# A change to a kernel

A Trainium2 kernel in raw Bass. Each change is traced through the code before it is run; then its result is given, and at the end why.

## The inputs

From the reference program:

~~~python
kernel_name = 'mk_adj_resnorm_d4_adj_r2_343e44'
~~~

The reference program's inputs, by name, type and shape:

~~~text
x: float32 [32, 256, 384]
adj: bool [32, 256, 256]
L0_gnn_W: float32 [12, 384, 32]
L0_gnn_b: float32 [32]
L0_gnn_w_src: float32 [12, 32, 1]
L0_gnn_w_dst: float32 [12, 32, 1]
L0_gnn_H_w: float32 [384, 384]
L0_gnn_H_b: float32 [384]
L1_gnn_Wq: float32 [384, 384]
L1_gnn_bq: float32 [384]
L1_gnn_Wk: float32 [384, 384]
L1_gnn_bk: float32 [384]
L1_gnn_Wv: float32 [384, 384]
L1_gnn_bv: float32 [384]
L1_gnn_Wf: float32 [384, 384]
L1_gnn_bf: float32 [384]
L2_gnn_W: float32 [12, 384, 32]
L2_gnn_b: float32 [32]
L2_gnn_w_src: float32 [12, 32, 1]
L2_gnn_w_dst: float32 [12, 32, 1]
L2_gnn_H_w: float32 [384, 384]
L2_gnn_H_b: float32 [384]
L3_gnn_W: float32 [12, 384, 32]
L3_gnn_b: float32 [32]
L3_gnn_w_src: float32 [12, 32, 1]
L3_gnn_w_dst: float32 [12, 32, 1]
L3_gnn_H_w: float32 [384, 384]
L3_gnn_H_b: float32 [384]
~~~

## The kernel

This version passes the check below. Parts that the changes do not touch are left out, as marked.

~~~python
import concourse.bass as bass
from concourse import mybir
from contextlib import ExitStack
P = 128
WSCALE = 64.0
EPS = 1e-5
NEG = 9.0e15
class Graph:
    def __init__(self, pairs, layer, half, parity):
        self.pairs, self.layer, self.half, self.p = pairs, layer, half, parity
        self.s = half * 2 + parity
    def moved(self, halves, parity):
        half, layer = self.half + halves, self.layer
# ... lines 14 to 20 left out
    def prev(self):
        return self.moved(0, 0) if self.p == 1 else self.moved(-1, 1)
# ... lines 23 to 30 left out
class Signal:
    def __init__(self, sem, graphs, layers, per=1):
        self.sem, self.graphs, self.layers, self.per = sem, graphs, layers, per
    def at(self, graph, k=None):
        base = sum(self.per * self.graphs for layer in self.layers if layer < graph.layer)
        if graph.layer not in self.layers:
            return base
        value = graph.s * self.per + (base + (self.per if k is None else k))
        return max(value, 0) if isinstance(value, int) else value
class ParitySignal:
    def __init__(self, sems, graphs):
        self.sems, self.graphs = sems, graphs
    def of(self, graph):
        return self.sems[graph.p]
    def at(self, graph):
        if graph.layer < 0:
            return 0
        return graph.half * 16 + (graph.layer * 16 * (self.graphs // 2) + 16)
def residual_graph_layers(nc, a, out):
    f32, f16, bf16, u8 = mybir.dt.float32, mybir.dt.float16, mybir.dt.bfloat16, mybir.dt.uint8
    ALU, ACT, AX = mybir.AluOpType, mybir.ActivationFunctionType, mybir.AxisListType
    B, N, C = a["x"].shape
    NT, KC = N // P, C // P
    HEADS = 12
    E = C // HEADS
# ... lines 56 to 58 left out
    DH = C // MH
    DV = DH + 1
    LAYERS, ATT = 4, 1
    GATS = tuple(layer for layer in range(LAYERS) if layer != ATT)
    NW = 4
    BANK = 512
    x_dram = a["x"].rearrange("b (t p) c -> b p t c", p=P)
# ... lines 66 to 78 stand in the diff
        x_hi = sb("x_hi", [P, 2, KC, N], f16)
        x_lo = sb("x_lo", [P, 2, KC, N], f16)
        w_stage = sb("w_stage", [P, 2, KC, C])
        w_hi = sb("w_hi", [P, 4, KC, C], f16)
        w_lo = sb("w_lo", [P, 4, KC, C], f16)
        ident = sb("ident", [P, P])
        ident_bf = sb("ident_bf", [P, P], bf16)
        head_of = sb("head_of", [P, KC, HEADS])
        part_of = sb("part_of", [64, HEADS])
        pick_head = sb("pick_head", [64, HEADS, P], f16)
# ... lines 89 to 95 stand in the diff
        pick_row = sb("pick_row", [4, 2, P], f16)
        bias_col = sb("bias_col", [P, 2, KC])
        minus_half = sb("minus_half", [P, NT])
        w_scale_col = sb("w_scale_col", [P, NT, HEADS, 1])
        one = sb("one", [P, KC, 1])
        minus_one = sb("minus_one", [P, NT])
        eps_whole = sb("eps_whole", [P, NT])
        eps_half = sb("eps_half", [P, NT])
# ... lines 104 to 112 stand in the diff
        D = sb("D", [P, NT, HEADS])
        b_node = sb("b_node", [P, 2, NT, HEADS])
        neg_adj = sb("neg_adj", [P, 2, NT, N], f16)
# ... lines 116 to 125 left out
        buf_a = sb("buf_a", [P, NW * NT * N // 2])
        buf_b = sb("buf_b", [P, 2, 2 * NT * HEADS * EV])
        buf_c = sb("buf_c", [P, 2 * NT * C])
        buf_d = sb("buf_d", [P, 2 * NT * C])
        buf_e = sb("buf_e", [P, NT * HEADS * EV])
        buf_f = sb("buf_f", [P, NT * C])
# ... lines 132 to 137 stand in the diff
        t_flat = ps_t[:, :, :].rearrange("p t c -> p (t c)")
        tr_ps = t_flat[:, 0:KC * N].rearrange("p (k n) -> p k n", k=KC)
        x_loaded = ParitySignal([sem("x_loaded0"), sem("x_loaded1")], B)
        res_loaded = ParitySignal([sem("res_loaded0"), sem("res_loaded1")], B)
        mask_loaded = ParitySignal([sem("mask_loaded0"), sem("mask_loaded1")], B)
        saved = ParitySignal([sem("saved0"), sem("saved1")], B)
        xt_ready = Signal(sem("xt_ready"), B, range(LAYERS))
        hi_ready = Signal(sem("hi_ready"), B, range(LAYERS))
        lo_ready = Signal(sem("lo_ready"), B, range(LAYERS))
        y_ready = Signal(sem("y_ready"), B, range(LAYERS))
        stats_ready = Signal(sem("stats_ready"), B, range(LAYERS))
        mv_ready = Signal(sem("mv_ready"), B, range(LAYERS))
        veps_ready = Signal(sem("veps_ready"), B, range(LAYERS))
        rstd_ready = Signal(sem("rstd_ready"), B, range(LAYERS))
        mr_ready = Signal(sem("mr_ready"), B, range(LAYERS))
        shift_ready = Signal(sem("shift_ready"), B, range(LAYERS))
        normed = Signal(sem("normed"), B, range(LAYERS), 2)
# ... lines 155 to 163 left out
        def split_product(dst, lhs_hi, lhs_lo, w, more):
            for k in range(KC):
                nc.tensor.matmul(dst, lhs_hi(k), w_hi[:, w, k, :], start=(k == 0), stop=False)
                nc.tensor.matmul(dst, lhs_hi(k), w_lo[:, w, k, :], start=False, stop=False)
                last = nc.tensor.matmul(dst, lhs_lo(k), w_hi[:, w, k, :], start=False,
                                        stop=(k == KC - 1 and not more))
            return last
        def add_bias(dst, layer, which, **kw):
            return nc.tensor.matmul(dst, pick_row[:, which, :], bias_row[:, layer % 2, :], start=False, stop=True, **kw)
        def project(slot, hi, lo, layer, tile=None, bias=None):
            for t in range(NT) if tile is None else (tile,):
                last = split_product(ps_h[:, t, 0:C], lambda k: hi[:, k, t * P:(t + 1) * P],
                                     lambda k: lo[:, k, t * P:(t + 1) * P], slot, bias is not None)
                if bias is not None:
                    last = add_bias(ps_h[:, t, 0:C], layer, bias)
# ... lines 179 to 197 left out
        def normalise_factors(graph, eps):
            nc.gpsimd.wait_ge(mv_ready.sem, mv_ready.at(graph))
            nc.gpsimd.tensor_tensor(var_eps[:, :], mean_var[:, :, 1], eps, ALU.add).then_inc(veps_ready.sem, 1)
# ... lines 201 to 204 left out
            nc.gpsimd.tensor_tensor(mean_rstd[:, :], mean_var[:, :, 0], rstd[:, :], ALU.mult)\
                .then_inc(mr_ready.sem, 1)
            nc.gpsimd.wait_ge(mr_ready.sem, mr_ready.at(graph))
            nc.gpsimd.tensor_tensor(shift[:, :], mean_rstd[:, :], minus_one[:, :], ALU.mult)\
                .then_inc(shift_ready.sem, 1)
        def normalise_apply(graph):
            nc.scalar.wait_ge(shift_ready.sem, shift_ready.at(graph))
            nc.scalar.wait_ge(saved.of(graph), saved.at(graph.before()))
            for t in range(NT):
                nc.scalar.activation(x_out[:, graph.p, t, :], y[:, t, :], ACT.Identity, bias=shift[:, t:t + 1],
                                     scale=rstd[:, t:t + 1]).then_inc(normed.sem, 1)
        w_att = buf_a[:, :].bitcast(f16).rearrange("p (i t n) -> p i t n", i=NW, t=NT)
# ... lines 217 to 220 left out
        z = buf_d[:, 0:NT * C].rearrange("p (t h e) -> p t h e", t=NT, h=HEADS)
        z_flat = buf_d[:, 0:NT * C].rearrange("p (t c) -> p t c", t=NT)
        z_exp = buf_d[:, NT * C:2 * NT * C].rearrange("p (t c) -> p t c", t=NT)
        th = buf_e[:, 0:NT * C].rearrange("p (t c) -> p t c", t=NT)
# ... lines 225 to 228 left out
        sd_ps = t_flat[:, 0:NT * 2 * HEADS].rearrange("p (t c) -> p t c", t=NT)
        sT_ps = t_flat[0:HEADS, N:2 * N]
        dT_ps = t_flat[0:HEADS, 2 * N:3 * N]
# ... lines 232 to 235 left out
        hb_ready = Signal(sem("hb_ready"), B, GATS)
        tht_sb_ready = Signal(sem("tht_sb_ready"), B, GATS)
        sd_ps_ready = Signal(sem("sd_ps_ready"), B, GATS)
# ... lines 239 to 245 stand in the diff
        parts_ready = Signal(sem("parts_ready"), B, GATS)
        above_ready = Signal(sem("above_ready"), B, GATS)
        v_scaled = Signal(sem("v_scaled"), B, GATS)
# ... lines 249 to 267 left out
        over_ready = Signal(sem("over_ready"), B, GATS, len(OFFLOADED))
        w_offloaded = Signal(sem("w_offloaded"), B, GATS, len(OFFLOADED))
        summed = Signal(sem("summed"), B, GATS, HEADS)
# ... lines 271 to 277 stand in the diff
        def wait_weights(eng, g, h):
            if h in OFFLOADED:
# ... lines 280 to 289 left out
        probsT = [buf_b[:, 1, V_WORDS:V_WORDS + NT * N].bitcast(f16).rearrange("p (r t q) -> p r t q", r=2, t=NT),
                  neg_adj[:, :, :, :]]
        qT = [buf_c[:, q * NT * C:(q + 1) * NT * C].bitcast(f16).rearrange("p (r k n) -> p r k n", r=2, k=KC)
              for q in range(2)]
        kT = [b.bitcast(f16).rearrange("p (r k n) -> p r k n", r=2, k=KC)
              for b in (h_sb[:, :, :, :].rearrange("p t h e -> p (t h e)")[:, 0:NT * C], buf_d[:, 0:NT * C])]
        att = buf_e[:, 0:NT * C].rearrange("p (t h e) -> p t h e", t=NT, h=MH)
        att_flat = buf_e[:, 0:NT * C].rearrange("p (t c) -> p t c", t=NT)
        att_parts = buf_g[:, 0:NT * C].bitcast(f16).rearrange("p (i k n) -> p i k n", i=2, k=KC)
        att_hi, att_lo = att_parts[:, 0], att_parts[:, 1]
        neg_mask = [buf_f[:, 0:NT * N // 2].bitcast(bf16).rearrange("p (t k) -> p t k", t=NT),
                    buf_d[:, NT * C:NT * C + NT * N // 2].bitcast(bf16).rearrange("p (t k) -> p t k", t=NT)]
        qk_raw = buf_b[:, 0, V_WORDS:V_WORDS + KC * N].rearrange("p (k n) -> p k n", k=KC)
        qk_ps = ps_h[:, :, :].rearrange("p t c -> p (t c)")[:, 0:KC * N].rearrange("p (k n) -> p k n", k=KC)
# ... lines 304 to 342 left out
        def split_weights_hi(act, layer, which):
            i = order.index((layer, which))
            act.wait_ge(w_loaded[i % 2], 16 * (i // 2 + 1))
            nc.scalar.activation(w_hi[:, slot_of[layer, which]], w_stage[:, i % 2], ACT.Copy, scale=WSCALE)\
                .then_inc(w_hi_ready, 1)
        def split_weights_lo(dve, layer, which):
            i = order.index((layer, which))
            dve.wait_ge(w_hi_ready, i + 1)
            nc.vector.scalar_tensor_tensor(w_lo[:, slot_of[layer, which]], w_stage[:, i % 2], WSCALE,
                                           w_hi[:, slot_of[layer, which]], op0=ALU.mult, op1=ALU.subtract)\
# ... lines 353 to 360 left out
        def load_rows(sp, layer):
            if layer > 0:
                sp.wait_ge(rows_ready, layer)
            for i, r in enumerate(rows_of(layer)):
                for q in range(2):
                    row = 2 * i + q
                    sp.dma_start(row_in[row:row + 1, :].rearrange("o (h e) -> o h e", e=r.shape[-1]), r)\
# ... lines 368 to 374 left out
        def prepare_rows(dve, layer):
            def chain(ins):
                count["prep"] += 1
# ... lines 378 to 383 stand in the diff
            chain(nc.vector.scalar_tensor_tensor(bias_row[:, layer % 2], row_hi[:, :], row_pq[:, 1:2],
                                                 row_in[:, :], op0=ALU.mult, op1=ALU.add))
            if layer == ATT:
                last = nc.vector.tensor_scalar(bias_col[:, 0, :], bias_col[:, 0, :], 1.0 / DH ** 0.5, None, ALU.mult)
            else:
                for i in range(2):
                    w = w_score[:, i, :].rearrange("p (k o) -> p k o", o=1).to_broadcast([P, KC, HEADS])
                    last = nc.vector.tensor_tensor(score_mat[:, layer % 2, :, i * HEADS:(i + 1) * HEADS],
                                                   head_of[:, :, :], w, ALU.mult)
# ... lines 393 to 397 left out
        def load_x(sp, g):
            if g.layer > 0 and isinstance(g.half, int) and g.half < 2:
# ... lines 400 to 414 stand in the diff
        START = graph(0, 0, 0)
        END = graph(LAYERS - 1, B // 2 - 1, 1)
        def exists(g):
            return 0 <= g.layer < LAYERS
# ... lines 419 to 422 left out
        def prepares_next(g):
            return g.is_number(3) and g.layer + 1 < LAYERS
# ... lines 425 to 434 left out
        with nc.Block() as block:
            @block.sync
            def _(sp):
# ... lines 438 to 443 left out
                sp.dma_start(row_pq[:, :], a["c_row_pq"]).then_inc(small_loaded, 16)
# ... lines 445 to 451 left out
            def _(pool):
# ... lines 453 to 459 left out
                nc.gpsimd.memset(s_parts[:, :, :], 0.0).then_inc(const_ready, 1)
                pool.wait_ge(const_ready, 1)
            @block.vector
            def _(dve):
# ... lines 464 to 467 left out
                src = row_pq[:, 2:4].rearrange("p (w o) -> p w o", o=1).to_broadcast([4, 2, P])
                nc.vector.tensor_copy(pick_row[:, :, :], src)
                src = part_of[:, :].rearrange("p (h o) -> p h o", o=1).to_broadcast([64, HEADS, P])
                nc.vector.tensor_copy(pick_head[:, :, :], src).then_inc(pick_ready, 1)
# ... lines 472 to 474 left out
        with nc.Block() as block:
            @block.sync
            def _(sp):
# ... lines 478 to 495 left out
                sp.wait_ge(saved.of(END.prev()), saved.at(END.prev()))
                sp.wait_ge(saved.of(END), saved.at(END))
            @block.tensor
            def _(pe):
                def transpose_x(g):
                    pe.wait_ge(x_loaded.of(g), x_loaded.at(g))
                    transpose_tiles(x_in[:, g.p]).then_inc(xt_ready.sem, 1)
                def values(g, t):
                    if t == 0:
                        pe.wait_ge(lo_ready.sem, lo_ready.at(g))
                        pe.wait_ge(gate_t_ready.sem, gate_t_ready.at(g.prev()))
# ... lines 507 to 540 left out
                def broadcast_s(g, j):
                    if j == 0:
                        pe.wait_ge(parts_ready.sem, parts_ready.at(g))
                    if j < 2:
                        wait_all_weights(pe, g.prev())
# ... lines 546 to 622 left out
                def score(g, h):
# ... lines 624 to 629 left out
                    for t in range(NT):
                        dst = ps_b[:, h % 2, t * N:(t + 1) * N]
# ... lines 632 to 643 left out
                def attend(g, h):
                    pe.wait_ge(pt_lo_ready.sem, pt_lo_ready.at(g, h + 1))
                    if h == 0:
                        pe.wait_ge(v_ready.sem, v_ready.at(g))
                        pe.wait_ge(att_ready.sem, att_ready.at(g.prev()))
# ... lines 649 to 659 left out
                def project_out(g, t):
                    if t == 0:
                        pe.wait_ge(attlo_ready.sem, attlo_ready.at(g))
                    project(slot_of[ATT, WF], att_hi, att_lo, g.layer, t, bias=1).then_inc(out_ready.sem, 1)
                def att_step(g):
                    n, b, ahead = g.next(), g.prev(), g.next().next()
                    for h in range(MH):
                        transpose_probs(g, h)
                        if h == 0:
                            pe.wait_ge(lo_ready.sem, lo_ready.at(n))
                            pe.wait_ge(y_ready.sem, y_ready.at(b.prev()))
# ... lines 671 to 729 left out
                def att_to_gat(g):
                    n, b, ahead = g.next(), g.prev(), g.next().next()
                    for h in range(MH):
                        transpose_probs(g, h)
                        if h == 0:
                            pe.wait_ge(y_ready.sem, y_ready.at(b.prev()))
# ... lines 736 to 775 left out
            def _(act):
                def load_mask(g):
# ... lines 778 to 781 left out
                    src = adjT_dram if is_gat(g) else adj_dram
                    act.dma_start(mask[:, g.p], src[g.s]).then_inc(mask_loaded.of(g), 16)
                def split_hi(g):
# ... lines 785 to 790 left out
                    nc.scalar.activation(x_hi[:, g.p], tr_ps, ACT.Copy).then_inc(hi_ready.sem, 1)
                def tanh_h(g):
                    act.wait_ge(h_ready.sem, h_ready.at(g))
                    nc.scalar.activation(th, ps_h[:, :, 0:C], ACT.Tanh, scale=1.0 / WSCALE).then_inc(th_ready.sem, 1)
                def keep_thT(g):
                    act.wait_ge(tht_ready.sem, tht_ready.at(g))
                    nc.scalar.activation(thT, tr_ps, ACT.Copy).then_inc(tht_sb_ready.sem, 1)
                def keep_h(g):
                    act.wait_ge(hb_ready.sem, hb_ready.at(g))
                    act.wait_ge(vals_ready.sem, vals_ready.at(g.prev()))
                    act.wait_ge(gvals_ready.sem, gvals_ready.at(g.prev()))
                    src = ps_h[:, :, 0:C].rearrange("p t (h e) -> p t h e", e=E)
                    nc.scalar.activation(h_sb[:, :, :, 0:E], src, ACT.Copy)\
                        .then_inc(h_sb_ready.sem, 1)
                def exp_gd(g):
                    act.wait_ge(relative_ready.sem, relative_ready.at(g))
                    nc.scalar.activation(D[:, :, :], below[:, :, :], ACT.Exp, scale=-0.2)
                    nc.scalar.activation(G[:, :, :], below[:, :, :], ACT.Exp, scale=-0.8)
                    nc.scalar.activation(b_node[:, g.p], above[:, :, :], ACT.Exp, scale=-0.8).then_inc(gd_ready.sem, 1)
                def negate_adj(g):
                    act.wait_ge(mask_loaded.of(g), mask_loaded.at(g))
                    nc.scalar.activation(neg_adj[:, g.p], mask[:, g.p], ACT.Copy, scale=-1.0)\
                        .then_inc(neg_adj_ready.sem, 1)
                def keep_vals_hi(g):
                    act.wait_ge(v_scaled.sem, v_scaled.at(g))
                    nc.scalar.activation(vals[g.p][:, 0, :, :, 0:EV], h_sb[:, :, :, :], ACT.Copy)\
                        .then_inc(vals_hi.sem, 1)
                def keep_gvals_hi(g):
                    act.wait_ge(gv_scaled.sem, gv_scaled.at(g))
                    nc.scalar.activation(vals[g.p][:, 0, :, :, EV:2 * EV], gvals, ACT.Copy).then_inc(gvals_hi.sem, 1)
                def gate_tanh(g):
                    act.wait_ge(gate_ps_ready.sem, gate_ps_ready.at(g))
                    act.wait_ge(gated_ready.sem, gated_ready.at(g.before()))
                    nc.scalar.activation(gate4[:, g.p], ps_h[:, :, 0:C], ACT.Tanh, scale=0.5 / WSCALE)\
                        .then_inc(gate_t_ready.sem, 1)
                def gate_scale(g):
                    act.wait_ge(gate_t_ready.sem, gate_t_ready.at(g))
                    nc.scalar.activation(gate4[:, g.p], gate4[:, g.p], ACT.Copy, scale=0.25, bias=0.25)\
                        .then_inc(gate_ready.sem, 1)
# ... lines 830 to 836 stand in the diff
                    if h == OFFLOADED[0]:
                        act.wait_ge(w_offloaded.sem, w_offloaded.at(g.prev()))
                    else:
# ... lines 840 to 846 stand in the diff
                        .then_inc(over_ready.sem, 1)
                def gat_step(g):
                    n, b, ahead = g.next(), g.prev(), g.next().next()
                    if exists(n):
# ... lines 851 to 857 left out
                    if exists(n):
# ... lines 859 to 863 left out
                    if exists(n):
                        exp_gd(n)
                        gate_tanh(n)
                    if exists(ahead):
                        split_hi(ahead)
                    if exists(n):
# ... lines 870 to 875 stand in the diff
                    act.wait_ge(q_ps_ready.sem, q_ps_ready.at(g))
                    act.wait_ge(k_split.sem, k_split.at(g.prev()))
                    for e in range(KC):
                        last = nc.scalar.activation(qk_raw[:, e, :], qk_ps[:, e, :], ACT.Identity,
                                                    bias=bias_col[:, 0, e:e + 1], scale=1.0 / (WSCALE * DH ** 0.5))
                    last.then_inc(q_ready.sem, 1)
                def keep_v_hi(g):
                    act.wait_ge(v_ps_ready.sem, v_ps_ready.at(g))
                    src = ps_h[:, :, 0:C].rearrange("p t (h e) -> p t h e", e=DH)
                    nc.scalar.activation(v_sb[g.p][:, 0, :, :, 0:DH], src, ACT.Copy, scale=1.0 / WSCALE)\
                        .then_inc(v_hi_ready.sem, 1)
                def exp_scores(g, h):
                    act.wait_ge(max_ready.sem, max_ready.at(g, h + 1))
                    act.wait_ge(pt_ps_ready.sem, pt_ps_ready.at(g, h - 1))
                    for t in range(NT):
                        last = nc.scalar.activation(probs[:, h % 2, t, :], ps_b[:, h % 2, t * N:(t + 1) * N],
                                                    ACT.Exp, bias=row_max[:, h % 2, t:t + 1])
                    last.then_inc(p_ready.sem, 1)
                def keep_probsT_hi(g, h):
                    act.wait_ge(pt_ps_ready.sem, pt_ps_ready.at(g, h + 1))
                    act.wait_ge(att_ps_ready.sem, att_ps_ready.at(g, h - 1))
                    nc.scalar.activation(probsT[h % 2][:, 0].rearrange("p t q -> p (t q)"), ps_b[:, h % 2, :],
                                         ACT.Copy).then_inc(pt_hi_ready.sem, 1)
                def att_split_hi(g):
                    act.wait_ge(attT_ready.sem, attT_ready.at(g))
                    act.wait_ge(out_ready.sem, out_ready.at(g.prev()))
                    nc.scalar.activation(att_hi[:, :, :], tr_ps, ACT.Copy).then_inc(atthi_ready.sem, 1)
                def att_step(g):
                    n, b, ahead = g.next(), g.prev(), g.next().next()
# ... lines 905 to 907 left out
                    if is_att(b):
                        normalise_apply(b.prev())
# ... lines 910 to 943 left out
                def gat_to_att(g):
                    n, b, ahead = g.next(), g.prev(), g.next().next()
# ... lines 946 to 952 left out
                    act.wait_ge(rows_ready, ATT + 1)
                    keep_q(n)
# ... lines 955 to 960 stand in the diff
                    n, b, ahead = g.next(), g.prev(), g.next().next()
                    load_mask(n)
                    keep_probsT_hi(g, 0)
                    exp_scores(g, 1)
                    normalise_apply(b.prev())
# ... lines 966 to 990 left out
                for layer in range(LAYERS):
                    if layer == ATT:
# ... lines 993 to 998 stand in the diff
            def _(dve):
                def split_lo(g):
                    dve.wait_ge(hi_ready.sem, hi_ready.at(g))
                    nc.vector.tensor_tensor(x_lo[:, g.p], tr_ps, x_hi[:, g.p], ALU.subtract)\
                        .then_inc(lo_ready.sem, 1)
# ... lines 1004 to 1023 stand in the diff
                    nc.vector.tensor_tensor(above[:, :, :], sd[:, :, 0:HEADS], m, ALU.add).then_inc(above_ready.sem, 1)
                    nc.vector.tensor_tensor(below[:, :, :], m, sd[:, :, HEADS:2 * HEADS], ALU.subtract)
# ... lines 1026 to 1028 left out
                def weights(g, j):
                    if j == 0:
                        dve.wait_ge(mask_loaded.of(g), mask_loaded.at(g))
# ... lines 1032 to 1035 left out
                    for h in (2 * j, 2 * j + 1):
                        if h in OFFLOADED:
                            continue
                        i = h % 2
# ... lines 1040 to 1046 stand in the diff
                    dve.wait_ge(vals_hi.sem, vals_hi.at(g))
                    nc.vector.tensor_tensor(vals[g.p][:, 1, :, :, 0:EV], h_sb[:, :, :, :],
                                            vals[g.p][:, 0, :, :, 0:EV], ALU.subtract).then_inc(vals_ready.sem, 1)
                def weigh_half(g, half):
# ... lines 1051 to 1055 left out
                    nc.vector.tensor_tensor(weighed[:, :, heads, :], sums[:, :, :, 0, :], b, ALU.mult)\
                        .then_inc(half_scaled.sem, 1)
                    dve.wait_ge(half_scaled.sem, half_scaled.at(g, half + 1))
                    nc.vector.tensor_tensor(weighed[:, :, heads, :], weighed[:, :, heads, :], sums[:, :, :, 1, :],
                                            ALU.subtract).then_inc(half_read.sem, 1)
                def gat_divide(g):
# ... lines 1062 to 1065 left out
                    dve.wait_ge(rden_ready.sem, rden_ready.at(g))
                    dve.wait_ge(gated_ready.sem, gated_ready.at(g.prev()))
                    nc.vector.tensor_tensor(z, weighed[:, :, :, 0:E], r.to_broadcast([P, NT, HEADS, E]), ALU.mult)\
# ... lines 1069 to 1077 stand in the diff
                    settle(g)
                    normalise_moments(g)
                def gat_step(g):
                    n, b, ahead = g.next(), g.prev(), g.next().next()
# ... lines 1082 to 1093 left out
                    if exists(n):
                        keep_scores(n)
                    weights(g, 5)
                    if exists(n):
                        max_targets(n)
                        split_s(n)
                        relative_scores(n)
                    if exists(b):
                        normalise_rows(b)
                    if exists(n):
                        if prepares_next(g):
                            prepare_rows(dve, g.layer + 1)
                        weights(n, 0)
                    if exists(ahead):
                        split_lo(ahead)
                    if exists(n):
                        keep_vals_lo(n)
                def negate_mask(g):
                    dve.wait_ge(mask_loaded.of(g), mask_loaded.at(g))
                    dve.wait_ge(s_ready.sem, s_ready.at(g.before()))
                    nc.vector.tensor_scalar(neg_mask[g.p], mask[:, g.p], -1.0, NEG, ALU.add, ALU.mult)\
                        .then_inc(negm_ready.sem, 1)
                def keep_k(g):
                    dve.wait_ge(k_ps_ready.sem, k_ps_ready.at(g))
                    dve.wait_ge(q_split.sem, q_split.at(g))
                    for e in range(KC):
                        last = nc.vector.tensor_scalar(qk_raw[:, e, :], qk_ps[:, e, :], 1.0 / WSCALE,
                                                       bias_col[:, 1, e:e + 1], ALU.mult, ALU.add)
                    last.then_inc(k_ready.sem, 1)
                def max_scores(g, h):
                    dve.wait_ge(s_ready.sem, s_ready.at(g, h + 1))
                    dve.wait_ge(p_ready.sem, p_ready.at(g, h - 1))
                    nc.vector.tensor_reduce(row_max[:, h % 2, :], ps_b[:, h % 2, :].rearrange("p (t k) -> p t k", t=NT),
                                            AX.X, ALU.max, negate=True).then_inc(max_ready.sem, 1)
                def keep_probsT_lo(g, h):
                    dve.wait_ge(pt_hi_ready.sem, pt_hi_ready.at(g, h + 1))
                    nc.vector.tensor_tensor(probsT[h % 2][:, 1].rearrange("p t q -> p (t q)"), ps_b[:, h % 2, :],
                                            probsT[h % 2][:, 0].rearrange("p t q -> p (t q)"), ALU.subtract)\
                        .then_inc(pt_lo_ready.sem, 1)
                def keep_v_lo(g):
                    dve.wait_ge(v_hi_ready.sem, v_hi_ready.at(g))
                    nc.vector.scalar_tensor_tensor(v_sb[g.p][:, 1, :, :, 0:DH],
                                                   ps_h[:, :, 0:C].rearrange("p t (h e) -> p t h e", e=DH),
                                                   1.0 / WSCALE, v_sb[g.p][:, 0, :, :, 0:DH],
                                                   op0=ALU.mult, op1=ALU.subtract).then_inc(v_ready.sem, 1)
                def att_divide(g):
                    dve.wait_ge(att_ps_ready.sem, att_ps_ready.at(g))
                    dve.wait_ge(attT_ready.sem, attT_ready.at(g.prev()))
# ... lines 1142 to 1151 left out
                def add_residual(g):
                    dve.wait_ge(out_ready.sem, out_ready.at(g))
                    dve.wait_ge(res_loaded.of(g), res_loaded.at(g))
                    dve.wait_ge(normed.sem, normed.at(g.prev()))
                    nc.vector.scalar_tensor_tensor(y[:, :, :], ps_h[:, :, 0:C], 1.0 / WSCALE, x_res[:, g.p],
                                                   op0=ALU.mult, op1=ALU.add).then_inc(y_ready.sem, 1)
# ... lines 1158 to 1199 left out
                def first(g):
                    if g.layer == 0:
                        split_lo(g)
                        keep_scores(g)
                        max_targets(g)
                        split_s(g)
                        relative_scores(g)
                        weights(g, 0)
                        keep_vals_lo(g)
                        split_lo(g.next())
                    gat_step(g)
                def gat_to_att(g):
                    n, b, ahead = g.next(), g.prev(), g.next().next()
# ... lines 1213 to 1234 left out
                def att_to_gat(g):
                    n, b, ahead = g.next(), g.prev(), g.next().next()
# ... lines 1237 to 1247 left out
                    keep_probsT_lo(g, 4)
                    keep_probsT_lo(g, 5)
                    add_residual(b)
                    normalise_rows(b)
                    max_targets(n)
                    split_s(n)
                    dve.wait_ge(tht_ready.sem, tht_ready.at(n))
                    att_divide(g)
                    relative_scores(n)
                    dve.wait_ge(pt_ps_ready.sem, pt_ps_ready.at(g))
                    weights(n, 0)
                    keep_vals_lo(n)
# ... lines 1260 to 1262 left out
                for layer in range(LAYERS):
# ... lines 1264 to 1267 left out
                gat_divide(END)
                elu(END)
                normalise_rows(END)
# ... lines 1271 to 1279 stand in the diff
                    nc.gpsimd.tensor_tensor(z_exp, z_flat, gate4[:, g.p], ALU.mult)\
                        .then_inc(gated_ready.sem, 1)
                    pool.wait_ge(gated_ready.sem, gated_ready.at(g))
                    pool.wait_ge(normed.sem, normed.at(g.prev()))
                    nc.gpsimd.tensor_tensor(y[:, :, :], z_exp, x_res[:, g.p], ALU.add).then_inc(y_ready.sem, 1)
                def scale_values(g):
# ... lines 1286 to 1289 left out
                    nc.gpsimd.tensor_tensor(h_sb[:, :, :, E:EV], d, w_scale_col[:, :, :, :], ALU.mult)\
                        .then_inc(scaled_d_ready.sem, 1)
                    nc.gpsimd.tensor_tensor(h_sb[:, :, :, 0:E], h_sb[:, :, :, 0:E],
                                            d.to_broadcast([P, NT, HEADS, E]), ALU.mult).then_inc(v_scaled.sem, 1)
                    pool.wait_ge(v_scaled.sem, v_scaled.at(g))
                    pool.wait_ge(scaled_d_ready.sem, scaled_d_ready.at(g))
                    if is_att(g.prev()):
                        pool.wait_ge(out_ready.sem, out_ready.at(g.prev().prev()))
                    nc.gpsimd.tensor_tensor(gvals, h_sb[:, :, :, :], gg.to_broadcast([P, NT, HEADS, EV]), ALU.mult)\
                        .then_inc(gv_scaled.sem, 1)
                def keep_gvals_lo(g):
                    pool.wait_ge(gvals_hi.sem, gvals_hi.at(g))
                    pool.wait_ge(gv_scaled.sem, gv_scaled.at(g))
                    nc.gpsimd.tensor_tensor(vals[g.p][:, 1, :, :, EV:2 * EV], gvals,
                                            vals[g.p][:, 0, :, :, EV:2 * EV], ALU.subtract).then_inc(gvals_ready.sem, 1)
                ones = one[:, :, :].to_broadcast([P, KC, N])
                def split_q(g):
                    pool.wait_ge(q_ready.sem, q_ready.at(g))
                    pool.wait_ge(s_ready.sem, s_ready.at(g.before()))
                    nc.gpsimd.tensor_tensor(qT[g.p][:, 0], qk_raw[:, :, :], ones, ALU.mult).then_inc(q_hi_ready.sem, 1)
                    pool.wait_ge(q_hi_ready.sem, q_hi_ready.at(g))
                    nc.gpsimd.tensor_tensor(qT[g.p][:, 1], qk_raw[:, :, :], qT[g.p][:, 0], ALU.subtract)\
                        .then_inc(q_split.sem, 1)
                def split_k(g):
                    pool.wait_ge(k_ready.sem, k_ready.at(g))
                    if is_gat(g.prev()):
                        pool.wait_ge(vals_ready.sem, vals_ready.at(g.prev()))
                        pool.wait_ge(gvals_ready.sem, gvals_ready.at(g.prev()))
                    nc.gpsimd.tensor_tensor(kT[g.p][:, 0], qk_raw[:, :, :], ones, ALU.mult).then_inc(k_hi_ready.sem, 1)
# ... lines 1319 to 1321 left out
                def offloaded_weights(g, h):
                    pool.wait_ge(over_ready.sem, over_ready.at(g, OFFLOADED.index(h) + 1))
                    if h < NW:
                        pool.wait_ge(summed.sem, summed.at(g.prev()))
                    else:
                        pool.wait_ge(summed.sem, summed.at(g, h - NW + 1))
# ... lines 1328 to 1330 left out
                def step(g):
# ... lines 1332 to 1348 left out
                    if exists(n) and is_gat(n):
# ... lines 1350 to 1355 left out
                for layer in range(LAYERS):
                    pipeline(pool, layer, first, step, step)
                gat_back(END)
                normalise_factors(END, eps_half[:, :])
# ... lines 1360 to 1363 left out
def kernel(**inputs):
    import numpy as np
# ... lines 1366 to 1368 left out
    arrays = {"x": np.asarray(inputs["x"])}
    adj = np.asarray(inputs["adj"])
    arrays["adj"] = adj
    arrays["adjT"] = adj.transpose(0, 2, 1)
    for name in _WEIGHTS:
        w = np.asarray(inputs[name])
# ... lines 1375 to 1383 left out
        arrays[name] = w
    heads, e, chunks = 12, 32, 3
    p = np.arange(128)
    arrays["c_ident"] = np.eye(128, dtype=np.float32)
# ... lines 1388 to 1394 stand in the diff
        v = np.ascontiguousarray(v)
        ins[f"in_{name}"] = v
        args[name] = nc.dram_tensor(f"in_{name}", v.shape, _mybir.dt.from_np(v.dtype), kind="ExternalInput").ap()
    out = nc.dram_tensor("out_x", arrays["x"].shape, _mybir.dt.float32, kind="ExternalOutput").ap()
# ... lines 1399 to 1401 left out
~~~

## The check

Each version is built for the chip and then run in the instruction-level simulator with its race detector on. The run must end, and the outputs must be finite and agree with the reference within bounds. A version can fail by a data race, a semaphore race, a deadlock, NaN or inf, wrong values, a read of memory that it has not written, or a refusal by the build. The simulator fills memory that was never written with NaN and refuses most reads of bytes that still belong to an earlier tile.

## Change 1, to the kernel above

~~~diff
--- before.py
+++ after.py
@@ -66,13 +66,13 @@
     out_dram = out.rearrange("b (t p) c -> b p t c", p=P)
     adj_dram = a["adj"].rearrange("b (t p) m -> b p t m", p=P)
     adjT_dram = a["adjT"].rearrange("b (t p) n -> b p t n", p=P)
+    x_kept = nc.dram_tensor("x_kept", [B, N, C], f32, kind="Internal").ap().rearrange("b (t p) c -> b p t c", p=P)
     ctx = ExitStack()
     with ctx:
         def sb(name, shape, dt=f32):
             return ctx.enter_context(nc.sbuf_tensor(name, shape, dt))
         def sem(name):
             return ctx.enter_context(nc.semaphore(name))
-        x_all = sb("x_all", [P, B, NT, C])
         x_in = sb("x_in", [P, 2, NT, C])
         x_res = sb("x_res", [P, 2, NT, C])
         mask = sb("mask", [P, 2, NT, N], u8)
@@ -89,7 +89,7 @@
         w_score = sb("w_score", [P, 2, KC])
         score_mat = sb("score_mat", [P, 2, KC, 2 * HEADS])
         ones12 = sb("ones12", [HEADS, P])
-        row_pq = sb("row_pq", [4, 4])
+        row_pq = sb("row_pq", [4, 5])
         row_in = sb("row_in", [4, C])
         row_hi = sb("row_hi", [4, C], f16)
         bias_row = sb("bias_row", [4, 2, C], f16)
@@ -104,9 +104,9 @@
         sd = sb("sd", [P, NT, 2 * HEADS])
         d_max = sb("d_max", [HEADS, 1])
         d_max_diag = sb("d_max_diag", [HEADS, HEADS])
-        s_pos = sb("s_pos", [HEADS, N])
         s_parts = sb("s_parts", [64, 2, N], f16)
         below = sb("below", [P, NT, HEADS])
+        minus_d = sb("minus_d", [P, 2, NT, HEADS])
         above = sb("above", [P, NT, HEADS])
         over = sb("over", [P, NT, N], bf16)
         G = sb("G", [P, NT, HEADS])
@@ -132,6 +132,7 @@
         buf_g = sb("buf_g", [P, NT * HEADS * EV])
         y = sb("y", [P, NT, C])
         x_out = sb("x_out", [P, 2, NT, C])
+        x_plus = sb("x_plus", [P, NT, C])
         def ps(name):
             return ctx.enter_context(nc.psum_tensor(name, [P, 2, BANK], f32))
         ps_t, ps_h, ps_b, ps_o = ps("ps_t"), ps("ps_h"), ps("ps_b"), ps("ps_o")
@@ -239,7 +240,6 @@
         sd_ready = Signal(sem("sd_ready"), B, GATS)
         sdt_ready = Signal(sem("sdt_ready"), B, GATS)
         dmax_ready = Signal(sem("dmax_ready"), B, GATS)
-        spos_ready = Signal(sem("spos_ready"), B, GATS)
         diag_ready = Signal(sem("diag_ready"), B, GATS)
         dmax_ps_ready = Signal(sem("dmax_ps_ready"), B, GATS)
         s_hi_ready = Signal(sem("s_hi_ready"), B, GATS)
@@ -271,7 +271,7 @@
         rden_ready = Signal(sem("rden_ready"), B, GATS)
         z_ready = Signal(sem("z_ready"), B, GATS)
         zexp_ready = Signal(sem("zexp_ready"), B, GATS)
-        zpos_ready = Signal(sem("zpos_ready"), B, GATS)
+        xplus_ready = Signal(sem("xplus_ready"), B, GATS)
         elu_ready = Signal(sem("elu_ready"), B, GATS)
         delta_ready = Signal(sem("delta_ready"), B, GATS)
         gated_ready = Signal(sem("gated_ready"), B, GATS)
@@ -378,6 +378,8 @@
                 ins.then_inc(prep_step, 1)
                 dve.wait_ge(prep_step, count["prep"])
             dve.wait_ge(small_loaded, 16 * (N_CONSTANTS + (layer + 1) * N_ROWS))
+            if layer != ATT:
+                chain(nc.vector.tensor_scalar(row_in[:, :], row_in[:, :], row_pq[:, 4:5], None, ALU.add))
             chain(nc.vector.tensor_scalar(row_in[:, :], row_in[:, :], WSCALE, None, ALU.mult))
             chain(nc.vector.tensor_copy(row_hi[:, :], row_in[:, :]))
             chain(nc.vector.tensor_scalar(row_in[:, :], row_in[:, :], row_pq[:, 0:1], None, ALU.mult))
@@ -400,15 +402,15 @@
                 for stored in graphs_stored_before(g):
                     sp.wait_ge(saved.of(stored), saved.at(stored))
             sp.wait_ge(xt_ready.sem, xt_ready.at(g.before()))
-            src = x_dram[g.s] if g.layer == 0 else x_all[:, g.s]
+            src = x_dram[g.s] if g.layer == 0 else x_kept[g.s]
             sp.dma_start(x_in[:, g.p], src).then_inc(x_loaded.of(g), 16)
         def load_res(sp, g):
             sp.wait_ge(y_ready.sem, y_ready.at(g.before()))
-            src = x_dram[g.s] if g.layer == 0 else x_all[:, g.s]
+            src = x_dram[g.s] if g.layer == 0 else x_kept[g.s]
             sp.dma_start(x_res[:, g.p], src).then_inc(res_loaded.of(g), 16)
         def store(sp, g):
             sp.wait_ge(normed.sem, normed.at(g))
-            dst = out_dram[g.s] if g.layer == LAYERS - 1 else x_all[:, g.s]
+            dst = out_dram[g.s] if g.layer == LAYERS - 1 else x_kept[g.s]
             sp.dma_start(dst, x_out[:, g.p]).then_inc(saved.of(g), 16)
         def graph(layer, half, parity):
             return Graph(B // 2, layer, half, parity)
@@ -830,7 +832,11 @@
                 def exp_z(g):
                     act.wait_ge(z_ready.sem, z_ready.at(g))
                     act.wait_ge(y_ready.sem, y_ready.at(g.prev()))
-                    nc.scalar.activation(z_exp, z_flat, ACT.Exp).then_inc(zexp_ready.sem, 1)
+                    nc.scalar.activation(z_exp, z_flat, ACT.Exp, bias=minus_one[:, 0:1]).then_inc(zexp_ready.sem, 1)
+                def add_one(g):
+                    act.wait_ge(res_loaded.of(g), res_loaded.at(g))
+                    act.wait_ge(delta_ready.sem, delta_ready.at(g.prev()))
+                    nc.scalar.activation(x_plus[:, :, :], x_res[:, g.p], ACT.Copy, bias=1.0).then_inc(xplus_ready.sem, 1)
                 def differences(g, h):
                     act.wait_ge(relative_ready.sem, relative_ready.at(g))
                     act.wait_ge(bcast_ready.sem, bcast_ready.at(g, h // 2 + 1))
@@ -840,7 +846,7 @@
                         act.wait_ge(w_offloaded.sem, w_offloaded.at(g, OFFLOADED.index(h)))
                     for m in range(NT):
                         last = nc.scalar.activation(over[:, m, :], ps_b[:, h // 2 % 2, h % 2 * N:(h % 2 + 1) * N],
-                                                    ACT.Relu, bias=below[:, m, h:h + 1], scale=-1.0)
+                                                    ACT.Relu, bias=minus_d[:, g.p, m, h:h + 1], scale=-1.0)
                     last.then_inc(relu_ready.sem, 1)
                     act.wait_ge(relu_ready.sem, relu_ready.at(g, OFFLOADED.index(h) + 1))
                     nc.scalar.activation(over[:, :, :], over[:, :, :], ACT.Sign, scale=-1.0)\
@@ -870,6 +876,8 @@
                         keep_vals_hi(n)
                         keep_gvals_hi(n)
                         differences(n, OFFLOADED[0])
+                    if exists(n):
+                        add_one(g)
                     if exists(b):
                         normalise_apply(b)
                 def keep_q(g):
@@ -955,6 +963,7 @@
                     differences(g, OFFLOADED[1])
                     normalise_apply(b)
                     split_hi(ahead)
+                    add_one(g)
                     exp_z(g)
                     exp_scores(n, 0)
                 def att_to_gat(g):
@@ -993,6 +1002,7 @@
                         pipeline(act, layer, att_step, att_step, att_to_gat)
                     else:
                         pipeline(act, layer, first, gat_step, gat_to_att if layer + 1 == ATT else gat_step)
+                add_one(END)
                 exp_z(END)
                 normalise_apply(END)
             @block.vector
@@ -1004,20 +1014,18 @@
                 def keep_scores(g):
                     dve.wait_ge(sd_ps_ready.sem, sd_ps_ready.at(g))
                     nc.vector.tensor_copy(sd[:, :, :], sd_ps).then_inc(sd_ready.sem, 1)
+                    nc.vector.tensor_scalar(minus_d[:, g.p], sd_ps[:, :, HEADS:2 * HEADS], -1.0, None, ALU.mult)
                 def max_targets(g):
                     dve.wait_ge(sdt_ready.sem, sdt_ready.at(g))
                     nc.vector.tensor_reduce(d_max[:, :], dT_ps, AX.X, ALU.max).then_inc(dmax_ready.sem, 1)
+                    nc.vector.tensor_copy(s_parts[0:HEADS, g.p, :], sT_ps).then_inc(s_hi_ready.sem, 1)
                     dve.wait_ge(dmax_ready.sem, dmax_ready.at(g))
-                    nc.vector.tensor_scalar(s_pos[:, :], sT_ps, d_max[:, 0:1], 0.0, ALU.add, ALU.max)\
-                        .then_inc(spos_ready.sem, 1)
                     nc.vector.tensor_scalar(d_max_diag[:, :], ident[0:HEADS, 0:HEADS], d_max[:, 0:1], None, ALU.mult)\
                         .then_inc(diag_ready.sem, 1)
                 def split_s(g):
-                    part = lambda q: s_parts[32 * q:32 * q + HEADS, g.p, :]
-                    dve.wait_ge(spos_ready.sem, spos_ready.at(g))
-                    nc.vector.tensor_copy(part(0), s_pos[:, :]).then_inc(s_hi_ready.sem, 1)
                     dve.wait_ge(s_hi_ready.sem, s_hi_ready.at(g))
-                    nc.vector.tensor_tensor(part(1), s_pos[:, :], part(0), ALU.subtract).then_inc(parts_ready.sem, 1)
+                    nc.vector.tensor_tensor(s_parts[32:32 + HEADS, g.p, :], sT_ps, s_parts[0:HEADS, g.p, :],
+                                            ALU.subtract).then_inc(parts_ready.sem, 1)
                 def relative_scores(g):
                     dve.wait_ge(dmax_ps_ready.sem, dmax_ps_ready.at(g))
                     m = dmax_ps.rearrange("p (o h) -> p o h", o=1).to_broadcast([P, NT, HEADS])
@@ -1040,7 +1048,7 @@
                         dve.wait_ge(summed.sem, summed.at(g, h - NW + 1))
                         for m in range(NT):
                             last = nc.vector.scalar_tensor_tensor(
-                                w_att[:, h % NW, m, :], ps_b[:, j % 2, i * N:(i + 1) * N], below[:, m, h:h + 1],
+                                w_att[:, h % NW, m, :], ps_b[:, j % 2, i * N:(i + 1) * N], minus_d[:, g.p, m, h:h + 1],
                                 mask[:, g.p, m, :], op0=ALU.is_lt, op1=ALU.mult)
                         last.then_inc(w_ready.sem, 1)
                 def keep_vals_lo(g):
@@ -1069,9 +1077,7 @@
                         .then_inc(z_ready.sem, 1)
                 def elu(g):
                     dve.wait_ge(zexp_ready.sem, zexp_ready.at(g))
-                    nc.vector.tensor_scalar(z_flat, z_flat, 0.0, -1.0, ALU.max, ALU.add).then_inc(zpos_ready.sem, 1)
-                    dve.wait_ge(zpos_ready.sem, zpos_ready.at(g))
-                    nc.vector.scalar_tensor_tensor(z_exp, z_exp, 1.0, z_flat, op0=ALU.min, op1=ALU.add)\
+                    nc.vector.scalar_tensor_tensor(z_exp, z_exp, 1.0, z_flat, op0=ALU.min, op1=ALU.max)\
                         .then_inc(elu_ready.sem, 1)
                 def normalise_rows(g):
                     normalise_stats(g)
@@ -1271,9 +1277,9 @@
             @block.gpsimd
             def _(pool):
                 def gat_back(g):
-                    pool.wait_ge(res_loaded.of(g), res_loaded.at(g))
+                    pool.wait_ge(xplus_ready.sem, xplus_ready.at(g))
                     pool.wait_ge(elu_ready.sem, elu_ready.at(g))
-                    nc.gpsimd.tensor_tensor(z_flat, z_exp, x_res[:, g.p], ALU.subtract)\
+                    nc.gpsimd.tensor_tensor(z_flat, z_exp, x_plus[:, :, :].rearrange("p t c -> p t c"), ALU.subtract)\
                         .then_inc(delta_ready.sem, 1)
                     pool.wait_ge(gate_ready.sem, gate_ready.at(g))
                     pool.wait_ge(delta_ready.sem, delta_ready.at(g))
@@ -1388,7 +1394,7 @@
     arrays["c_head_of"] = np.stack([((k * 128 + p)[:, None] // e == np.arange(heads)[None]) for k in range(chunks)],
                                    axis=1).astype(np.float32)
     arrays["c_part_of"] = (p[:64, None] % 32 == np.arange(heads)[None]).astype(np.float32)
-    arrays["c_row_pq"] = np.array([[0, 1, 1, 0], [1, -1, 1, 0], [0, 1, 0, 1], [1, -1, 0, 1]], np.float32)
+    arrays["c_row_pq"] = np.array([[0, 1, 1, 0, 1], [1, -1, 1, 0, 1], [0, 1, 0, 1, 0], [1, -1, 0, 1, 0]], np.float32)
     nc = bacc.Bacc("TRN2", target_bir_lowering=False, num_devices=1)
     args, ins = {}, {}
     for name, v in arrays.items():
~~~

### Trace

1. The diff in order.
- `x_all` (SBUF) becomes `x_kept`, an Internal DRAM tensor. It is used by `load_x`, `load_res` and `store`.
- `row_pq` grows to [4, 5], and `c_row_pq` gets a fifth column, 1 1 0 0.
- `s_pos` and `spos_ready` go. `minus_d` [P, 2, NT, HEADS] and `x_plus` arrive.
- `zpos_ready` is replaced by `xplus_ready`.
- `prepare_rows` adds column 4 to `row_in` in GAT layers.
- `exp_z` gets a bias of -1. `add_one` is new on ScalarE, with three call sites.
- `differences` and `weights` read `minus_d` in place of `below`.
- `keep_scores`, `max_targets`, `split_s`, `elu` and `gat_back` are rewritten.

2. Does the new ELU compute the same value? The old form was max(z,0) - 1 + min(exp z, 1), which is elu(z). The new bias makes z' = z + 1. `exp_z` gives exp(z' - 1) = exp z, and `op0=ALU.min, op1=ALU.max` gives max(min(exp z, 1), z + 1). At z = 2 this is max(1, 3) = 3 = elu + 1. At z = -1 it is max(0.368, 0) = 0.368 = elu + 1. `gat_back` subtracts x + 1, which leaves elu - x. The arithmetic agrees.

3. Does z really gain 1? The rows are `row = 2 * i + q`, so rows 0 and 1 belong to bias 0, and column 4 touches only them. The 1 is added before the multiplication by `WSCALE`, so it becomes 64. `keep_h` copies `ps_h` after `hb_ready`, and `w_scale_col` carries the denominator. The normalised weights sum to one, so a constant 1 in h passes to z. `tanh_h` waits for `h_ready`, a signal distinct from `hb_ready`; the bias is therefore added after the tanh if the names hold, though the PE lines are left out. `pick_row` still uses columns 2:4. The added instruction goes through `chain`, which increments and waits, so the read-after-write on `row_in` is closed.

4. Is the comparison the same? Before, max(s + dmax, 0) < dmax - d. Since dmax - d is at least 0, that equals s < -d. With s = 0.3, dmax = 1, d = -0.5: 1.3 < 1.5, and now 0.3 < 0.5, both true. With s = -3, d = dmax = 1: 0 < 0 was false, and now -3 < -1 is true. The clamp therefore matters in that case.

5. Correction of step 4 by the meaning of that case. Before, a source with s + dmax below 0 compared 0 with dmax - d, false only where d equals dmax. On the new side s + d = -2 is negative and the indicator is 1, which is the plain test s + d < 0. The old value sat on the clamp edge. Is the indicator combined with a term that tolerates both? `above` and `below` feed the exponentials as before the change. `weighed` subtracts `sums[..., 1, :]` after scaling by `b_node`, so the split between the two branches depends on the sign of s + d. The new test gives that sign exactly. The source of the broadcast `s_parts` is the raw s in high and low f16 halves, summed in fp32. The value is at least as faithful as before.

6. `minus_d` writers and readers. `keep_scores` writes parity `g.p`. `weights(g, 5)` of the current graph runs after `keep_scores(n)`, and the two slots keep them apart. `differences` waits for `relative_ready`, raised by a later DVE instruction; queues there are strict FIFO. Could `keep_scores(n)` overwrite b's slot while ScalarE still reads it? `broadcast_s(g, j)` runs `wait_all_weights(pe, g.prev())` for j < 2, which includes `w_offloaded` of b, itself after `over_ready`. `weights(g, ...)` follows that broadcast. Closed. The slot is fp32, with a [P, 1] slice, which is legal as bias and as scalar.

7. The second read of `sd_ps`. `tensor_copy(sd, sd_ps).then_inc(sd_ready)` comes first, and then `tensor_scalar(minus_d, sd_ps...)` carries no increment. With KC = 3 and KC * N inside 1024 columns, N = 256 fits. Then `sd_ps` is columns 0:48, `sT_ps` 256:512 (bank 0), and `dT_ps` 512:768 (bank 1). If PE waits only for `sd_ready` before transposing into `sT_ps`, it can write bank 0 while DVE reads it. The bytes are disjoint, but the Trainium skill's PSUM page says same bank and quadrant from two engines collides on the chip. PE's waits there are left out. The later overwrite of the same bytes is held by later DVE signals. This remains an open risk that the printed lines do not settle.

8. `split_s` now reads `sT_ps` after `diag_ready`. The matmul that follows writes `dmax_ps`, whose columns are left out. `s_hi_ready` comes from the copy in `max_targets`, and `split_s` waits for it. Reuse of `sT_ps` bytes falls after `parts_ready` and `relative_ready` if PE waits for either; no removed wait was on PE. PSUM reads and partition starts 0 and 32 are legal, and each instruction has one PSUM tensor input.

9. `add_one` counts. `gat_step(g)` calls it when n exists, `gat_to_att(g)` once, and END once after the loop, so each GAT graph gets one increment in order. At START `delta_ready.at(prev)` is 0. At the first graph of layer 2, prev is an ATT graph and `at` gives B, reached after layer 0. In a middle step it waits for delta of b, which `normalise_apply(b)` just behind it needs anyway. For END, `add_one` waits for delta of END.prev(), already applied. `res_loaded(g)` depends on `load_res(g)`, which waits for `y_ready` of g.before(); that does not depend on step g. SP's order is left out, but no printed wait forms a cycle.

10. `x_res` and `x_plus`. The pool no longer waits for `res_loaded`, but `xplus_ready` is raised by an instruction behind that wait, so the later `y` add is ordered too. The reload of `x_res` waits for `y_ready`. `x_plus` is rewritten only after delta of the previous graph. `elu` no longer writes `z_flat`, and `gat_back` writes it after `elu_ready`. `minus_one` is listed with the constants prepared before the main block, so its bias read is of written bytes.

11. `x_kept`: `store` raises `saved`, and `load_x` waits for the stored graphs before it reads. The waits are the same as with `x_all`, and the semaphore's full 16 means that the data has landed. SBUF shrinks by B tiles of 3 KiB against one new tile.

12. Forecast: arithmetic, counts and buffer reuse hold. The riskiest access is the uncounted `minus_d` read of `sd_ps`; byte order is closed by later DVE signals, while a bank overlap with the transposes stays possible. A pass is the likelier outcome, and a bank conflict is the main alternative.

Verdict before the run: it passes the check (chance of passing: 66 in 100).

### Result

The version failed with a data race.

~~~text
PsumBankConflict: PSUM bank conflict (core 0): PE WRITE(ps_t) and the earlier DVE READ(ps_t) both use PSUM bank 0, partitions 0-31, and nothing orders them: the earlier instruction is DVE instruction #15 and engine PE is only synchronized with DVE instructions through #14.
Prior Instruction I-10824 : DVE TensorScalarPtr out=[dt.float32@minus_d_set:[[48, 128], [1, 24]]] in=[dt.float32@ps_t_set+12:[[1024, 128], [24, 2], [1, 12]], -1] op0=AluOpType.mult reverse0=False op1=AluOpType.bypass reverse1=False apply_transpose=False is_tensor_scalar_addr=False is_scalar_tensor_tensor=False is_tensor_tensor_scan=False negate_second_output=False 
Current Instruction I-672 :  PE Matmult wait:S[sd_ready]>=1 out=[dt.float32@ps_t_set+256:[[1024, 12], [1, 128]]] in=[dt.float32@ident_set:[[128, 128], [1, 128]], dt.float32@sd_set:[[48, 128], [1, 12]]] start_tensor_calc=True stop_tensor_calc=True is_transpose=True tile_size=(128, 32) tile_position=(0, 0) 
~~~

## Trying a fix

Step 7 named this access as an open risk. DVE instruction #15 is the `minus_d` read of `sd_ps`; PE's transpose I-672 waits `sd_ready>=1`, raised by #14, and writes bank 0 at column 256. The last `sd_ps` read must raise `sd_ready`. `split_s` likewise reads `sT_ps` after `diag_ready`, likely PE's release for `dmax_ps`.

~~~diff
--- before.py
+++ after.py
@@ -1014,17 +1014,17 @@
                 def keep_scores(g):
                     dve.wait_ge(sd_ps_ready.sem, sd_ps_ready.at(g))
+                    nc.vector.tensor_scalar(minus_d[:, g.p], sd_ps[:, :, HEADS:2 * HEADS], -1.0, None, ALU.mult)
                     nc.vector.tensor_copy(sd[:, :, :], sd_ps).then_inc(sd_ready.sem, 1)
-                    nc.vector.tensor_scalar(minus_d[:, g.p], sd_ps[:, :, HEADS:2 * HEADS], -1.0, None, ALU.mult)
                 def max_targets(g):
                     dve.wait_ge(sdt_ready.sem, sdt_ready.at(g))
                     nc.vector.tensor_reduce(d_max[:, :], dT_ps, AX.X, ALU.max).then_inc(dmax_ready.sem, 1)
                     nc.vector.tensor_copy(s_parts[0:HEADS, g.p, :], sT_ps).then_inc(s_hi_ready.sem, 1)
-                    dve.wait_ge(dmax_ready.sem, dmax_ready.at(g))
-                    nc.vector.tensor_scalar(d_max_diag[:, :], ident[0:HEADS, 0:HEADS], d_max[:, 0:1], None, ALU.mult)\
-                        .then_inc(diag_ready.sem, 1)
                 def split_s(g):
                     dve.wait_ge(s_hi_ready.sem, s_hi_ready.at(g))
                     nc.vector.tensor_tensor(s_parts[32:32 + HEADS, g.p, :], sT_ps, s_parts[0:HEADS, g.p, :],
                                             ALU.subtract).then_inc(parts_ready.sem, 1)
+                    dve.wait_ge(dmax_ready.sem, dmax_ready.at(g))
+                    nc.vector.tensor_scalar(d_max_diag[:, :], ident[0:HEADS, 0:HEADS], d_max[:, 0:1], None, ALU.mult)\
+                        .then_inc(diag_ready.sem, 1)
                 def relative_scores(g):
                     dve.wait_ge(dmax_ps_ready.sem, dmax_ps_ready.at(g))
~~~

DVE runs in order, so `sd_ready` on the later copy covers the `minus_d` read, and `diag_ready` now follows the last read of `sT_ps`. Every signal keeps its one increment per graph, and each printed `max_targets` is followed directly by `split_s`, so the move adds no cycle. No memory is added. The main risk is a fault that the early stop hid, such as `add_one` waiting for a load that SP issues late. A pass is likelier. Chance of passing: 77 in 100.

The patched version passed the check.

The run confirms that the two moves together remove the reported conflict; the patched version was not run on a chip. The first move cures the fault with no new wait and keeps the change. The second rests on a guess at left-out PE lines, marked "likely", and no run tested it alone. The diagonal now comes after the low-half subtraction in `split_s`.

## Why change 1 failed

The rule comes from the Trainium skill's PSUM page: a VectorE read and a TensorE write in one bank and 32-partition quadrant need an order, whatever their columns. Before the change, the copy to `sd` was the last reader of `sd_ps` in `keep_scores`, so its increment protected the bank.

A chip would be exposed too. The skill page reports `PSUM_COLLISION` with status 1004 for overlapping TensorE-write and VectorE accesses even on disjoint columns, with wrong data possible for the reader. How often these two would overlap was not run.

The trace in hindsight. Step 7 found the exact pair and the bank, then left it open: "PE's waits there are left out". Step 12 set it below a pass.

For the first graph the printed code nearly settles it. In `first`, `keep_scores(g)` is followed at once by `max_targets(g)`, which begins with `dve.wait_ge(sdt_ready.sem, sdt_ready.at(g))`. There, if `sdt_ready` is raised by the last transpose as its name says, DVE can signal nothing between the added read and the end of the transposes, so no PE wait on a later DVE increment could have ordered that read without a deadlock. In `gat_step`, `weights(g, 5)` stands between the two, so the argument does not carry over to every graph.

Step 8 weighed the reuse of bytes and did not ask about the bank. The changed `split_s` reads `sT_ps` in a place where `diag_ready` was already raised. The matmul into `dmax_ps` and the columns of `dmax_ps` are not printed, so a second conflict is possible but was not shown by a run. Later reuse of the `sT_ps` bytes does not answer a bank conflict. In the patched version `diag_ready` is raised after that read, so a matmul that waits for it is ordered.

Step 4 said the old test "equals s < -d"; its own example with d = dmax refutes that.

To carry over. When a PSUM read is added behind an instruction whose increment releases TensorE, check whether the released write also waits for an increment raised by that read or by a later DVE instruction, and compare bank and quadrant rather than bytes. If DVE's next step waits for that TensorE result, no later increment can order the added read where it stands; it can stand before the increment that releases TensorE, carry an increment that TensorE waits for, or use another bank or quadrant.
